# A change to a kernel

A Trainium2 kernel in raw Bass. Each change is traced through the code before it is run; then its result is given, and at the end why.

## The inputs

From the reference program:

~~~python
kernel_name = 'mk_adaln_d1_jaxref_r8_9622e4'
~~~

The reference program's inputs, by name, type and shape:

~~~text
L0_attn_input: float32 [8, 512, 128]
L0_attn_qkv: float32 [128, 3, 16, 64]
L0_attn_q_bias: float32 [16, 64]
L0_attn_positional: float32 [32, 16, 64]
L0_attn_out_kernel: float32 [1024, 128]
L0_attn_out_bias: float32 [128]
L0_ffn_Wg: float32 [128, 16]
L0_ffn_bg: float32 [16]
L0_ffn_W1: float32 [16, 128, 512]
L0_ffn_b1: float32 [16, 512]
L0_ffn_W2: float32 [16, 512, 128]
L0_ffn_b2: float32 [16, 128]
L0_c: float32 [8, 128]
L0_wmod: float32 [128, 768]
~~~

## The kernel

This version passes the check below. Parts that the changes do not touch are left out, as marked.

~~~python
from contextlib import ExitStack
import numpy as np
import concourse.bass as bass
from concourse import mybir
F32 = mybir.dt.float32
F32R = mybir.dt.float32r
BF16 = mybir.dt.bfloat16
U32 = mybir.dt.uint32
ALU = mybir.AluOpType
ACT = mybir.ActivationFunctionType
AX = mybir.AxisListType
P = 128
B, S, D = 8, 512, 128
HEADS, HD, FREQS = 16, 64, 32
PAIRS = HEADS // 2
NJ = B * PAIRS
TILES = B * S // P
QT = S // P
E, FF = 16, 512
CAP = B * S // E
NB = FF // P
# ... lines 22 to 27 left out
WP = 2 * P + P
RW = 3 * D + 1
NOWHERE = 8 * B * S
GW = [S, 384, 384]
NSLOT = 5
EARLY = 3
# ... lines 34 to 47 stand in the diff
    ctx = ExitStack()
    with ctx:
        def sb(name, shape, dt=F32):
            return ctx.enter_context(nc.sbuf_tensor(name, shape, dt))
# ... lines 52 to 54 left out
        modb = sb("modb", [P, B, 3, D])
        whi = sb("whi", [P, PAIRS, WP], F32R)
        wlo = sb("wlo", [P, PAIRS, WP], F32R)
        wvhi = sb("wvhi", [P, HEADS * HD], F32R)
        wvlo = sb("wvlo", [P, HEADS * HD], F32R)
        raw = sb("raw", [P, PAIRS * WALL + HEADS * HD])
        wall = raw[:, 0:PAIRS * WALL].rearrange("p (a w) -> p a w", a=PAIRS)
        wv = raw[:, PAIRS * WALL:]
        wohi = sb("wohi", [P, PAIRS, D], F32R)
        wolo = sb("wolo", [P, PAIRS, D], F32R)
        wmod = sb("wmod", [P, 6, D])
# ... lines 66 to 77 left out
        silu = sb("silu", [P, 4, B])
        mrow = sb("mrow", [B, 3, D])
        gtmp = sb("gtmp", [P, 2, B])
        modT = sb("modT", [P, 5, B])
# ... lines 82 to 86 left out
        hn = sb("hn", [P, S])
        vhi = sb("vhi", [P, S], F32R)
        vlo = sb("vlo", [P, S], F32R)
# ... lines 90 to 96 left out
        fill = sb("fill", [P, RW])
        h2T = sb("h2T", [P, S])
        wgc = sb("wgc", [P, B, 2 * E])
        c0 = sb("c0", [P, B, E])
        bga = sb("bga", [P, B])
        xh = sb("xh", [P, QT, D])
        xn = sb("xn", [P, QT, D])
# ... lines 104 to 118 left out
        v = sb("v", [P, 2, QT, S])
        srow = sb("srow", [P, 4, S])
        nmax = sb("nmax", [P, 2, 8])
# ... lines 122 to 128 stand in the diff
        w2 = prob[:, :, :, :].rearrange("p a b w -> p (a b w)")[:, 0:8 * NB * D] \
            .rearrange("p (r n d) -> p r n d", r=8, n=NB)
        w1hi, w1lo = (t[:, :, :].rearrange("p a w -> p (a w)")[:, 0:2 * NB * P]
                      .rearrange("p (i n d) -> p i n d", i=2, n=NB) for t in (whi, wlo))
# ... lines 133 to 141 left out
        h2hi, h2lo = (t[:, :].rearrange("p (t d) -> p t d", d=D) for t in (vhi, vlo))
        yidx = sb("yidx", [P, 4, ST], U32)
        bank = [ctx.enter_context(nc.psum_tensor(f"bank{i}", [P, 512], F32)) for i in range(8)]
        scb, trb, prb, otb, opb = bank[0:2], bank[2:4], bank[4:6], bank[6], bank[7]
        free = [*trb, *prb, *scb]
        xtb = prb[1]
# ... lines 148 to 158 stand in the diff
        class Chain:
            def __init__(self, eng, semaphore):
                self.eng, self.sem, self.n = eng, semaphore, 0
# ... lines 162 to 165 left out
        def wait(eng, name, value):
            if value > 0:
                eng.wait_ge(s[name], value)
        def waits(eng, *pairs):
            for name, value in pairs:
                wait(eng, name, value)
# ... lines 172 to 178 left out
        def g_of(tile, a0, a1):
            return tile[:, a0:a1, 0:2 * P].rearrange("p a (h c) -> p a h c", h=2)[:, :, :, HD:P]
        def g_mm(a0, a1):
            i = a0 // 4
            into = (scb[1] if a0 == 0 else trb[0], opb)[i]
            return into[:, (a0 - 4 * i) * P:(a1 - 4 * i) * P].rearrange("p (a h w) -> p a h w", h=2, w=HD)
        def b_mm(a0):
            return (prb[1] if a0 == 0 else otb)[HD:P, 480:496].rearrange("p (h a) -> p h a", h=2)
# ... lines 187 to 192 stand in the diff
        @block.sync
        def _(sp):
            sp.dma_start(x[:, 0:2, :], x_d[:, 0:2, :]).then_inc(s["x0"], 16)
# ... lines 196 to 198 left out
            sp.dma_start(h2T[HD:P, :], ktab_d).then_inc(s["ktab"], 16)
            sp.dma_start(consts[:, 512:], consts_d[:, 128:]).then_inc(s["consts"], 16)
            for h in range(2):
                sp.dma_start(kx[HD:P, h, :], ktab_d[:, 0:P]).then_inc(s["kxt"], 16)
# ... lines 203 to 213 left out
            def load_w1(e, slot):
                sp.dma_start(w1[:, slot, :, :], w1_d[e].rearrange("p (n d) -> p n d", n=NB))\
                    .then_inc(s[f"w{slot}"], 16)
# ... lines 217 to 219 left out
            def rows(e):
                sp.dma_start(slots[:, e % NSLOT, :, :], xbuf.rearrange("(e t p) w -> e p t w", p=P, t=ST)[e])\
                    .then_inc(s[f"xl{e % NSLOT}"], 16)
            def rows_of(e):
                return xbuf.rearrange("(e t p) w -> e p t w", p=P, t=ST)[e]
            def early_rows(e):
# ... lines 226 to 260 stand in the diff
                p = b - 1
# ... lines 262 to 267 stand in the diff
                early_rows(e)
            sp.wait_ge(s["pv"], NJ)
            sp.dma_start(iota, iota_d.to_broadcast([P, EARLY * CAP])).then_inc(s["iota"], 16)
# ... lines 271 to 275 left out
            sp.dma_start(b2, b2_d.rearrange("(a e) d -> a e d", a=1).to_broadcast([P, E, D])).then_inc(s["b2"], 16)
# ... lines 277 to 282 left out
            for e in range(E - NSLOT):
                if e < E - 8:
                    sp.wait_ge(s["ym"], ST * (e + 1))
                    load_w1(e + 8, e)
                    load_w2(e + 8, e)
                sp.wait_ge(s["y"], ST * (e + 1))
                rows(e + NSLOT)
        @block.gpsimd
        def _(gp):
# ... lines 292 to 298 stand in the diff
            last_token, last_row = gp.alloc_register("last_token"), gp.alloc_register("last_row")
            gp.reg_mov(last_token, B * S - 1)
            gp.reg_mov(last_row, E * CAP - 1)
# ... lines 302 to 304 left out
            gp.wait_ge(s["va0"], 1)
            gp.tensor_tensor(rstd[:, 0, 2:QT], vare[:, 0, 2:QT], mhalf[:, 2:QT], ALU.pow).then_inc(s["rs0"], 1)
            gp.wait_ge(s["va1"], 1)
            gp.tensor_tensor(rstd[:, 0, 0:2], vare[:, 0, 0:2], mhalf[:, 0:2], ALU.pow).then_inc(s["rs1"], 1)
# ... lines 309 to 318 left out
                    gp.tensor_copy(whi[q_cols(a0, a1, h)], wall[q_raw(a0, a1, h)]).then_inc(s["whp"], 1)
            def high_wk(a0, a1):
                gp.tensor_copy(whi[:, a0:a1, 2 * P:3 * P], wall[:, a0:a1, P:2 * P]).then_inc(s["whp"], 1)
# ... lines 322 to 327 left out
                gp.tensor_tensor(wvlo[:, half], wv[:, half], wvhi[:, half], ALU.subtract).then_inc(s["wv"], 1)
            def split_wv():
                half = slice(S, 2 * S)
                gp.tensor_copy(wvhi[:, half], wv[:, half]).then_inc(s["wv"], 1)
# ... lines 332 to 334 left out
                gp.tensor_copy(wohi[:, :, :], wo).then_inc(s["wos"], 1)
                gp.wait_ge(s["wos"], 1)
                gp.tensor_tensor(wolo[:, :, :], wo, wohi[:, :, :], ALU.subtract).then_inc(s["wos"], 1)
# ... lines 338 to 341 left out
            def copy(n, i):
                half = n & 1
                waits(gp, ("pch", 1), ("vhi", n + 1), ("vlo", n + 1))
                there, here = ((hhi, vhi), (hlo, vlo))[i]
                gp.tensor_copy(there[:, bass.ds(half, 1), :].rearrange("p a s -> p (a s)"), here[:, :])\
                    .then_inc(s["hld"], 1)
            def low(n):
                gp.wait_ge(s["vhi"], n + 1)
                gp.tensor_tensor(vlo[:, :], hn[:, :], vhi[:, :], ALU.subtract).then_inc(s["vlo"], 1)
            def biased(b):
                waits(gp, ("xtl", 16 * b), ("bga", 1))
# ... lines 353 to 359 stand in the diff
                gp.tensor_tensor(row[:, :, 0:D], row[:, :, 0:D], one(modb, p, 0).to_broadcast([P, QT, D]), ALU.add)\
                    .then_inc(s["h2"], 1)
            def modulate_last():
                for i in range(2):
                    there, n = row[:, 2 * i:2 * i + 2, 0:D], B + i
                    gp.wait_ge(s["xh"], n)
                    gp.tensor_tensor(there, xh[:, 2 * i:2 * i + 2, :], one(modb, B - 1, 1).to_broadcast([P, 2, D]),
                                     ALU.mult).then_inc(s["h2a"], 1)
                    gp.wait_ge(s["h2a"], n)
                    gp.tensor_tensor(there, there, one(modb, B - 1, 0).to_broadcast([P, 2, D]), ALU.add)\
# ... lines 370 to 376 stand in the diff
                waits(gp, ("filled", 64), ("gg", b), ("h2", b), ("thr", b), ("idx", b), ("x2st", 16 * b))
                for t in tiles:
                    gp.indirect_dma_start(out=xbuf, out_offset=bass.IndirectOffsetOnAxis(ap=sidx[:, t:t + 1], axis=0),
                                          in_=row[:, t, :], in_offset=None,
                                          bounds_check=last_row, oob_is_err=False).then_inc(s["scat"], 16)
            def low_q(j, h):
                waits(gp, ("pch", 1), ("qh", 2 * j + h + 1))
# ... lines 384 to 393 stand in the diff
                    j = 8 * b + a
                    if j > 0:
                        low_q(j, 1)
                    if first and a < 2:
                        (split_wv, split_wo)[a]()
                    if first and a in (1, 2):
                        copy(0, a - 1)
                    if first and a == 2:
                        high_wq(4, PAIRS)
                        high_wk(4, PAIRS)
                        low_wk(4, PAIRS, "whp", 4)
                    if first and a == 3:
                        low_wq(4, PAIRS, 0, "whp", 2)
                        low_wq(4, PAIRS, 1, "whp", 3)
                    if not last:
                        if a == 1:
                            root(0, b + 2)
                        if a in (5, 6):
                            copy(b + 1, a - 5)
                    if last and a == PAIRS - 2:
                        biased(B)
                    if not first:
                        if a == 0:
                            biased(b)
                        if a == 4:
                            modulate(b)
                        if a == 5:
                            gated(b)
                        if a == 6:
                            scatter(b, (0, 1))
                        if a == 7:
                            scatter(b, (2, 3))
                    if not last and a == 4:
                        low(b + 1)
                    divide(j, a % 2, 0)
                    if not first and a == 2:
                        root(1, b)
                    if not (last and a == PAIRS - 1):
                        low_q(j + 1, 0)
                    if last and a == PAIRS - 1:
                        gp.wait_ge(s["scat"], 64 * b)
                    else:
                        divide(j, a % 2, 1, *([("scat", 64 * b)] if a == 7 and not first else []))
            waits(gp, ("kt", 2), ("flp", 2), ("klt", 1))
            gp.tensor_tensor(klo[HD:P, 1, :], h2T[HD:P, :], khi[HD:P, 1, :], ALU.subtract).then_inc(s["klp"], 1)
# ... lines 439 to 471 left out
        def _(act):
# ... lines 473 to 524 left out
                act.activation(v[:, g, t, :], source[:, :], ACT.Copy).then_inc(s["ve"], tiles)
# ... lines 526 to 542 left out
            def exps(j, par, k):
                h, q = k // QT, ORDER[k % QT]
                act.wait_ge(s["tt"], 8 * j + k + 1)
# ... lines 546 to 556 stand in the diff
                act.activation(ohi[:, :], otb[:, :], ACT.Copy, scale=C_QKV * C_OUT).then_inc(s["oe"], 1)
            def token_rows(b):
                act.wait_ge(s["t_a"], b)
                wait(act, "scat", 64 * (b - 1))
                act.activation(row[:, :, D:2 * D], xtb[:, :].rearrange("p (t d) -> p t d", t=QT), ACT.Copy)\
                    .then_inc(s["x2"], 1)
            def xhat_last():
                act.wait_ge(s["x2"], B)
                act.wait_ge(s["nmr"], 1)
                for i in range(2):
                    for q in (2 * i, 2 * i + 1):
                        end = act.activation(xh[:, q, :], row[:, q, D:2 * D], ACT.Identity, bias=vare[:, 1, q:q + 1],
# ... lines 569 to 578 left out
            def gated_last():
                act.wait_ge(s["gate"], B)
                for t in range(QT):
                    end = act.activation(row[:, t, 2 * D:3 * D], modb[:, B - 1, 2, :], ACT.Copy,
                                         scale=rsm[:, 2, t:t + 1])
                end.then_inc(s["gg"], 1)
            def gates(b):
                act.wait_ge(s["lm"], b)
                act.activation(lgt[:, 2, :], lgt[:, 1, :], ACT.Exp).then_inc(s["lex"], 1)
            def turn(b, first, last):
                for a in range(PAIRS):
                    step(8 * b + a, a % 2, b, a, first, last)
            def step(j, par, b, a, first, last):
                before, after = not (first and a == 0), not (last and a == PAIRS - 1)
                high_q(j, 1)
                if not before:
# ... lines 595 to 605 stand in the diff
                        second_step(k)
# ... lines 607 to 613 stand in the diff
                        high(b + 1)
                    if k == 6 and a == 1 and not first:
                        token_rows(b)
                    if after and k == 5:
# ... lines 618 to 630 left out
            def high_wq(a0, a1, h):
                act.activation(whi[q_cols(a0, a1, h)], wall[q_raw(a0, a1, h)], ACT.Copy).then_inc(s["fhi"], 1)
# ... lines 633 to 637 left out
            batches(turn)
            def high_w1(r, landed):
# ... lines 640 to 646 stand in the diff
                act.wait_ge(s["pv"], NJ + i)
                act.activation(ohi[:, half], half_o[i][:, half], ACT.Copy, scale=C_QKV * C_OUT).then_inc(s["oe"], 1)
            token_rows(B)
            xhat_last()
            gates(B)
# ... lines 652 to 659 left out
            for g in range(E // 8):
                for r in range(8):
                    e, par = 8 * g + r, r % 2
                    for n in range(NB):
                        act.wait_ge(s["hm"], NB * e + n + 1)
                        act.activation(hid[:, par, n, :], bank[2 + n][:, 0:CAP], ACT.Relu,
                                       bias=smallT[:, bass.ds(16 + NB * e + n, 1)]).then_inc(s["hr"], 1)
# ... lines 667 to 671 left out
        def _(pe):
# ... lines 673 to 771 left out
            def scores(j, k):
# ... lines 773 to 779 left out
                if k % QT == 0:
                    if k == 0 or j in (0, NJ - 1):
                        pe.wait_ge(s["kl"], 2 * j + h + 1)
                wait(pe, "tt", 8 * j + k - 1)
# ... lines 784 to 786 left out
                else:
                    for i, (a, b) in enumerate(((qhi, khi), (qhi, klo), (qlo, khi))):
# ... lines 789 to 795 stand in the diff
                    else:
# ... lines 797 to 822 stand in the diff
                for i, (w, o) in enumerate(((wohi, ohi), (wohi, olo), (wolo, ohi))):
                    last = pe.matmul(opb[:, :], w[:, a, :], o[:, :], start=(a == 0 and i == 0),
                                     stop=(a == PAIRS - 1 and i == 2))
                last.then_inc(s["op"], 1)
            def turn_a(b):
                pe.wait_ge(s["x2t"], b)
                for q in range(QT):
                    last = pe.transpose(xtb[:, q * P:(q + 1) * P], h2T[:, q * P:(q + 1) * P], ident)
                last.then_inc(s["t_a"], 1)
# ... lines 832 to 865 left out
            def turn(b, first, last):
                for a in range(PAIRS):
                    step(8 * b + a, a % 2, b, a, first, last)
# ... lines 869 to 890 left out
            def step(j, par, b, a, first, last):
                before, after = not (first and a == 0), not (last and a == PAIRS - 1)
# ... lines 893 to 895 left out
                for k in range(8):
                    if k == 4 and a == 3 and first:
# ... lines 898 to 900 left out
                        pe.wait_ge(s["wlq"], 4)
                        pe.wait_ge(s["wlo_k"], 2)
                    if k == 4 and before and after:
                        project_q(j + 1, n, m, 0)
                    scores(j, k)
                    if k == 4 and a == 0 and first:
                        pe.wait_ge(s["whi"], 1)
                        pe.wait_ge(s["wlo"], 1)
                        pe.wait_ge(s["wlq"], 2)
# ... lines 910 to 916 stand in the diff
                            pe.wait_ge(s["vlo"], b + 2)
                        if first and a == 1:
                            pe.wait_ge(s["wv"], 3)
# ... lines 920 to 922 left out
                    if first and (a, k) == (2, 2):
                        pe.wait_ge(s["wos"], 2)
                        pe.wait_ge(s["wlo"], 2)
# ... lines 926 to 935 left out
                    if (a, k) == (5, 4) and first:
                        pe.wait_ge(s["ve"], j + 4)
                        column_sums()
                    if k == 5 and after:
                        project_k(j + 1, n, m)
                    if not before:
                        first_step(k)
                    if first and (a, k) == (1, 7):
                        pe.wait_ge(s["misc"], 48)
# ... lines 945 to 951 stand in the diff
                    if a in (1, 3, 4, 5) and not first:
                        pe.wait_ge(s[("x2", None, "le", "lge", "prx")[a - 1]], b)
                    if first and a == 5:
                        pe.wait_ge(s["wgc"], 2)
                    project_q(j + 1, n, m, 1, 8 * B if last and V_OF[a][0] else j + 4 if before else 2)
            pe.wait_ge(s["kxt"], 32)
            pe.wait_ge(s["klt"], 1)
            def fill_in(n):
                for _ in range(n):
                    pe.matmul(prb[0][:, :], wohi[:, 0, :], wohi[:, 0:4, :].rearrange("p a d -> p (a d)"),
# ... lines 962 to 971 stand in the diff
                for k in range(2 * i + 2):
                    c0_, c1_ = max(k * P, i * S // 2), (i + 1) * S // 2
                    for h in range(2):
# ... lines 975 to 981 stand in the diff
                half = slice(i * S // 2, (i + 1) * S // 2)
                if i:
                    fill_in(2)
                pe.wait_ge(s["ol"], NJ + i)
                for n, (w, o) in enumerate(((wohi, ohi), (wohi, olo), (wolo, ohi))):
                    end = pe.matmul(opb[:, half], w[:, PAIRS - 1, :], o[:, half], start=False, stop=(i == 1 and n == 2))
            end.then_inc(s["op"], 1)
# ... lines 989 to 1024 left out
            def hidden(e, r):
                pe.wait_ge(s["w1l"], e + 1)
                pe.wait_ge(s["xl"], e + 1)
                par = r % 2
# ... lines 1029 to 1072 left out
        def _(dve):
            link = Chain(dve, s["dch"])
            dve.memset(ones16[:, :], 1.0).then_inc(s["zero"], 1)
            link(dve.memset(fill[:, :], 0.0))
            dve.memset(fill[:, RW - 1:RW], float(NOWHERE)).then_inc(s["zero"], 1)
            def stats_of(i, q, source):
                return dve.bn_stats(stats[:, i, q, :], source)
            def aggregate(i, n):
                for q in range(QT):
# ... lines 1082 to 1088 stand in the diff
            def stats1(n, tiles=range(QT)):
# ... lines 1090 to 1097 stand in the diff
                    end = dve.tensor_scalar(xn[:, q, :], x_of(n, q), mom[:, 0, q, 0:1], rstd[:, 0, q:q + 1],
                                            ALU.subtract, ALU.mult)
                if q == QT - 1:
                    end.then_inc(s["xn"], 1)
# ... lines 1102 to 1117 stand in the diff
                dve.wait_ge(s[ready], 1)
                for q in (q0, q0 + 1):
# ... lines 1120 to 1127 stand in the diff
            def low_g(a0, a1, source, after, name):
                dve.wait_ge(s[source], after)
                dve.tensor_tensor(g_of(wlo, a0, a1), g_mm(a0, a1), g_of(whi, a0, a1), ALU.subtract)\
                    .then_inc(s[name], 1)
            first_xhat(2, "rs0", "xn0")
            first_xhat(0, "rs1", "xn")
            low_g(0, 1, "fhi", 3, "flo")
            dve.wait_ge(s["vh0"], 1)
# ... lines 1136 to 1143 left out
            dve.tensor_tensor(vlo[:, 0:2 * P], hn[:, 0:2 * P], vhi[:, 0:2 * P], ALU.subtract).then_inc(s["vlo"], 1)
            dve.wait_ge(s["kt"], 1)
            dve.tensor_tensor(klo[HD:P, 0, :], h2T[HD:P, :], khi[HD:P, 0, :], ALU.subtract).then_inc(s["klt"], 1)
            def late_columns():
                dve.wait_ge(s["mod_mm"], 2)
                dve.tensor_copy(modT[:, 2, :], trb[1][:, 0:B])
                dve.tensor_scalar(modT[:, 3, :], trb[1][:, B:2 * B], 1.0, None, ALU.add)
                dve.tensor_copy(modT[:, 4, :], trb[1][:, 2 * B:3 * B]).then_inc(s["modR"], 1)
            def scores(j, par, k):
                q = ORDER[k % QT]
                w = P * (q + 1)
                waits(dve, ("consts", 16), ("sc", 8 * j + k + 1), ("ex", 8 * j + k - 3))
# ... lines 1156 to 1165 stand in the diff
            def evac_q(j, a, h):
                dve.wait_ge(s["qp"], 2 * j + h + 1)
                dve.scalar_tensor_tensor(qx[:, h, :], prb[h][:, :], qbias[:, h, a:a + 1], qtab,
                                         ALU.add, ALU.mult).then_inc(s["qe"], 1)
            def low_k(j, h):
                source = opb if j == 0 else prb[0]
                dve.wait_ge(s["ke"], 2 * j + h + 1)
                dve.scalar_tensor_tensor(klo[0:HD, h, :], source[h * HD:(h + 1) * HD, :], C_QKV, khi[0:HD, h, :],
                                         ALU.mult, ALU.subtract).then_inc(s["kl"], 1)
# ... lines 1175 to 1183 left out
            def residual_half(i):
# ... lines 1185 to 1187 left out
                dve.scalar_tensor_tensor(h2T[:, half], opb[:, half], modT[:, 4, B - 1:B], h2T[:, half],
                                         ALU.mult, ALU.add).then_inc(s["x2t"], 1)
            def residual(b):
                dve.wait_ge(s["gates"], 2)
                dve.wait_ge(s["xtb"], b)
                dve.wait_ge(s["op"], 8 * b)
                dve.scalar_tensor_tensor(h2T[:, :], opb[:, :], modT[:, 4, b - 1:b], h2T[:, :], ALU.mult, ALU.add)\
                    .then_inc(s["x2t"], 1)
            def stats2(b, tiles=range(QT)):
                dve.wait_ge(s["x2"], b)
# ... lines 1198 to 1212 stand in the diff
            def xhat2(b, tiles=range(QT)):
                dve.wait_ge(s["rs2"], b)
                for q in tiles:
                    end = dve.tensor_scalar(xh[:, q, :], row[:, q, D:2 * D], mom[:, 1, q, 0:1],
                                            rstd[:, 1, q:q + 1], ALU.subtract, ALU.mult)
                if q == QT - 1:
                    end.then_inc(s["xh"], 1)
# ... lines 1220 to 1266 left out
                dve.tensor_copy(row[:, :, 3 * D:RW], token[:, (B - 1) * QT:B * QT][:, :, None]).then_inc(s["thr"], 1)
            def one_of(e, q):
                source = where if e == 0 else tmp2
# ... lines 1270 to 1281 left out
                dve.tensor_copy(sidx[:, :], tmp2).then_inc(s["idx"], 1)
# ... lines 1283 to 1304 left out
                dve.tensor_scalar(bga[:, :], modT[:, 4, :], bo[:, 0:1], None, ALU.mult).then_inc(s["bga"], 1)
# ... lines 1306 to 1308 left out
                    dve.tensor_copy(upper16[:, :], upper).then_inc(s["zero"], 1)
# ... lines 1310 to 1318 left out
                    dve.scalar_tensor_tensor(g_, sign, -1.0, size, ALU.add, ALU.mult).then_inc(s["gates"], 1)
# ... lines 1320 to 1362 left out
            def turn(b, first, last):
                for a in range(PAIRS):
                    step(8 * b + a, a % 2, b, a, first, last)
            def step(j, par, b, a, first, last):
                before, after = not (first and a == 0), not (last and a == PAIRS - 1)
                for k in range(8):
                    if k == 4 and before and after:
# ... lines 1370 to 1376 stand in the diff
                        low_k(j, 1)
                    if not before:
                        first_step(k)
                    if first and (a, k) == (1, 3):
                        low_g(4, PAIRS, "whi", 2, "wlo")
                    if first and (a, k) == (6, 5):
                        dve.tensor_scalar(base[:, :], desc, -float(CAP), float(E * CAP), ALU.mult, ALU.add)\
                            .then_inc(s["zero"], 1)
# ... lines 1385 to 1423 left out
                dve.tensor_copy(mrow[:, :, :].rearrange("p a d -> p (a d)"), otb[0:B, 0:3 * D]).then_inc(s["mev"], 1)
# ... lines 1425 to 1442 left out
            def divide_last():
                dve.wait_ge(s["rc"], 2 * NJ)
                for q in range(QT):
                    part = prob[:, 1, 1, QOFF[q]:QOFF[q] + P * (q + 1)]
                    end = dve.tensor_scalar(part, part, rsum[:, 1, 4 + q:5 + q], None, ALU.mult)
                end.then_inc(s["nml"], 1)
# ... lines 1449 to 1455 stand in the diff
                low_o_half(i)
            for i in range(2):
# ... lines 1458 to 1574 left out
~~~

## The check

Each version is built for the chip and then run in the instruction-level simulator with its race detector on. The run must end, and the outputs must be finite and agree with the reference within bounds. A version can fail by a data race, a semaphore race, a deadlock, NaN or inf, wrong values, a read of memory that it has not written, or a refusal by the build. The simulator fills memory that was never written with NaN and refuses most reads of bytes that still belong to an earlier tile.

## Change 1, to the kernel above

~~~diff
--- before.py
+++ after.py
@@ -34,14 +34,18 @@
 LAGGING = 5
 GROUPS = [[(q, 0) for q in range(4)], [(q, 1) for q in range(1, 4)], [(2, 2), (3, 2), (3, 3)]]
 QOFF = [0, 128, 384, 768]
-KOFF = [0, 512, 896, 1152]
+ROFF = [None, 0, 384, 640]
+TOP = QT - 1
+PAIRED = [[(0, 0), (1, 0), (2, 0)], [(1, 1), (2, 1), (2, 2)]]
+LOFF = [0, 384, 640]
+QUAD = 32
 PW = 1280
 V_FIRST = [(0, 0), (0, 3), (0, 1), (0, 2)]
 V_OF = [(0, 0, 3)] + [(0, 1, t) for t in range(4)] + [(1, 0, t) for t in range(3)]
 WALL = 3 * P + 2 * FREQS
 KLO = 1
 XHAT_FIRST = [(2, 1), (2, 3), (2, 6), (3, 2)]
-TURN = [0, 1, 2, 3, 4, 5]
+TURN = [0, 1, 2, 4]
 ORDER = [3, 2, 1, 0]
 def program(nc, x_d, xt_d, wall_d, wv_d, cols_d, wo_d, bo_d, wg_d, bg_d, w1_d, w2_d, b2_d, wmod_d,
             consts_d, ktab_d, iota_d, out_d):
@@ -122,7 +126,9 @@
         sums = sb("sums", [P, 2, 8])
         rsum = sb("rsum", [P, 2, 8])
         prob = sb("prob", [P, 2, 2, PW])
-        pt = sb("pt", [P, 2, PW])
+        pt = sb("pt", [P, 2, 2 * 3 * P])
+        quads = [raw[:, 8 * NB * D:8 * NB * D + S], wmod[:, 0:4, :].rearrange("p a d -> p (a d)")]
+        top = sb("top", [P, 3, S])
         ohi = sb("ohi", [P, S], F32R)
         olo = sb("olo", [P, S], F32R)
         w1 = raw[:, 0:8 * NB * D].rearrange("p (r n d) -> p r n d", r=8, n=NB)
@@ -148,11 +154,12 @@
         half_o = [otb, scb[1]]
         V_INTO = [opb, prb[1], trb[0], trb[1]]
         xbuf = nc.dram_tensor("xbuf", [E * CAP, RW], F32).ap()
+        moved = nc.dram_tensor("moved", [2, P, S], F32).ap()
         mod_dram = nc.dram_tensor("mod_rows", [B, 3 * D], F32).ap()
         names = ("ident vd consts open small wall0 wall1 wall2 w_v ktab kxt wlq x0 x1 wmod wmodb misc b2 wo zero "
-                 "e_silu silu wg_mm bias klt klp flp x0b xr st0 rst0 va0 rs0 xn0 t_x0 hn0 vh0 ql0 whp modR xtl xtb bga scr csum wgc fhi flo whi wlo wlo_k mod_mm modT mev mrow modb gates "
-                 "st1 st2 rst1 rs1 xn t_x hn vhi vlo hld wv qh ql kl kt wos ol x2t t_a t_s nmr "
-                 "sc tt ex rc nm tr evA evB pv oe qp qe kp ke vp ve op "
+                 "e_silu silu wg_mm bias klt klp flp x0b xr va0 rs0 xn0 t_x0 hn0 vh0 ql0 whp modR xtl xtb bga scr csum wgc fhi flo whi wlo wlo_k mod_mm modT mev mrow modb gates "
+                 "rst1 rs1 xn t_x hn vhi vlo hld wv qh ql kl kt wos ol x2t t_a t_s nmr "
+                 "sc tt ex rc nm nt tq put got tr evA evB pv oe qp qe kp ke vp ve op "
                  "dch pch va1 va2 x2 rst2 rs2 xh h2a h2 lt le lg lge lm lex oh gate gg pre prx idx scat filled x2st "
                  "xlh iota oneh h2h h2l lim nml tok xl0 xl1 xl2 xl3 xl4 thr w0 w1 w2 w3 w4 w5 w6 w7 w1h w1l tx xt xl hm hr ym y yi ysc0 ysc1 ysc2 ysc3").split()
         s = {n: sem("s_" + n) for n in names}
@@ -187,6 +194,12 @@
         def one(tile, b, *rest):
             return tile[(slice(None), bass.ds(b, 1)) + rest]
         lmax, esum, gate, emax, where, late, tmp1, tmp2 = (rsm[:, i, :] for i in range(8))
+        def top_of(par, h):
+            return top[:, 2 if h else par, :]
+        def group_last(h, g):
+            return top[:, 1 + h, :] if g == 0 else pt[:, h, ROFF[g]:ROFF[g] + GW[g]]
+        def rows_last(h, k, c0, c1):
+            return top[:, 1 + h, c0:c1] if k == 0 else pt[:, h, ROFF[k] + c0 - k * P:ROFF[k] + c1 - k * P]
         def down_bank(e, t):
             return bank[0] if e >= E - 2 and t == ST - 1 else bank[6 + e % 2]
         block = ctx.enter_context(nc.Block())
@@ -226,35 +239,6 @@
                 sp.dma_start(slots[:, e, :, 0:D], rows_of(e)[:, :, 0:D]).then_inc(s["xlh"], 16)
             def other_columns(e):
                 sp.dma_start(slots[:, e, :, D:RW], rows_of(e)[:, :, D:RW]).then_inc(s[f"xl{e}"], 16)
-            def turn(b, first, last):
-                if first:
-                    sp.wait_ge(s["klt"], 1)
-                    sp.wait_ge(s["klp"], 1)
-                    xt_of(0)
-                    sp.wait_ge(s["gates"], 2)
-                    sp.dma_start(mod_dram, mrow[:, :, :].rearrange("p a d -> p (a d)")).then_inc(s["mrow"], 16)
-                    sp.wait_ge(s["mrow"], 16)
-                    sp.dma_start(modb[:, :, :, :].rearrange("p b a d -> p (b a d)"),
-                                 mod_dram.rearrange("(o b) w -> o (b w)", o=1).to_broadcast([P, B * 3 * D]))\
-                        .then_inc(s["modb"], 16)
-                    sp.wait_ge(s["zero"], 2)
-                    for q in range(4):
-                        sp.dma_start(xbuf.rearrange("(p r) w -> p r w", p=P)[:, 8 * q:8 * q + 8, :],
-                                     fill[:, None, :].to_broadcast([P, 8, RW])).then_inc(s["filled"], 16)
-                    sp.wait_ge(s["flo"], 1)
-                    sp.wait_ge(s["flp"], 2)
-                    sp.wait_ge(s["wlo_k"], 2)
-                    sp.wait_ge(s["wlo"], 2)
-                    sp.wait_ge(s["wlq"], 4)
-                    sp.wait_ge(s["wv"], 3)
-                    sp.wait_ge(s["wg_mm"], 6)
-                    sp.wait_ge(s["vp"], 5)
-                    for e in range(8):
-                        load_w1(e, e)
-                else:
-                    store(b)
-                    sp.wait_ge(s["lt"], b)
-                    xt_of(b)
             def xt_of(n):
                 sp.dma_start(h2T[:, :], xt_d[:, n * S:(n + 1) * S]).then_inc(s["xtl"], 16)
             def store(b):
@@ -262,6 +246,66 @@
                 sp.wait_ge(s["x2"], b)
                 sp.dma_start(out_v[:, bass.ds(p, 1), :, :].rearrange("p a t d -> p (a t) d"),
                              row[:, :, D:2 * D]).then_inc(s["x2st"], 16)
+            def move_quads(j, par, h):
+                sp.wait_ge(s["tq"], 2 * j + h + 1)
+                wait(sp, "got", 32 * j)
+                sp.dma_start(moved[h], quads[h]).then_inc(s["put"], 16)
+                sp.wait_ge(s["put"], 16 * (2 * j + h + 1))
+                wait(sp, "pv", j - 1 + h)
+                sp.dma_start(top_of(par, h).rearrange("p (i w) -> p i w", i=4),
+                             moved[h].rearrange("(i k) (c w) -> (k c) i w", i=4, c=4)).then_inc(s["got"], 16)
+            def open_rows(r0, r1):
+                for r in range(r0, r1):
+                    sp.dma_start(xbuf.rearrange("(p r) w -> p r w", p=P)[:, r:r + 1, :],
+                                 fill[:, None, :]).then_inc(s["filled"], 16)
+            def mod_rows():
+                sp.wait_ge(s["gates"], 2)
+                sp.dma_start(mod_dram, mrow[:, :, :].rearrange("p a d -> p (a d)")).then_inc(s["mrow"], 16)
+            def mod_spread(n):
+                sp.wait_ge(s["mrow"], 16)
+                sp.dma_start(modb[:, n, :, :].rearrange("p a d -> p (a d)"),
+                             mod_dram[n:n + 1, :].to_broadcast([P, 3 * D])).then_inc(s["modb"], 16)
+            def weights_free():
+                sp.wait_ge(s["flo"], 1)
+                sp.wait_ge(s["flp"], 2)
+                sp.wait_ge(s["wlo_k"], 2)
+                sp.wait_ge(s["wlo"], 2)
+                sp.wait_ge(s["wlq"], 4)
+                sp.wait_ge(s["wv"], 3)
+                sp.wait_ge(s["wg_mm"], 6)
+                sp.wait_ge(s["vp"], 5)
+            def between(b, a):
+                if b == 0 and a in (2, 3, 4):
+                    open_rows(4 * (a - 2), 4 * (a - 1))
+                if (b, a) == (0, 5):
+                    mod_rows()
+                if (b, a) == (0, 6):
+                    for n in range(4):
+                        mod_spread(n)
+                if (b, a) == (0, 7):
+                    for n in range(4, B):
+                        mod_spread(n)
+                if b == 1 and a < 5:
+                    open_rows(12 + 4 * a, 16 + 4 * a)
+                if b > 0 and a == 1:
+                    store(b)
+                if b > 0 and a == 3:
+                    sp.wait_ge(s["lt"], b)
+                    xt_of(b)
+                if (b, a) == (2, 0):
+                    weights_free()
+                if b == 2:
+                    load_w1(a, a)
+            sp.wait_ge(s["klt"], 1)
+            sp.wait_ge(s["klp"], 1)
+            xt_of(0)
+            sp.wait_ge(s["zero"], 2)
+            def turn(b, first, last):
+                for a in range(PAIRS):
+                    if not (last and a == PAIRS - 1):
+                        move_quads(8 * b + a, a % 2, 0)
+                        move_quads(8 * b + a, a % 2, 1)
+                        between(b, a)
             batches(turn)
             sp.wait_ge(s["scat"], 64 * (B - 1))
             for e in range(EARLY):
@@ -292,7 +336,7 @@
             def root(i, n, added=False):
                 gp.wait_ge(s["pch"], 1)
                 if not added:
-                    gp.wait_ge(s[f"rst{i + 1}"], n)
+                    gp.wait_ge(s[f"rst{i + 1}"], n - 1 + i)
                     gp.tensor_scalar(vare[:, i, :], mom[:, i, :, 1], EPS, None, ALU.add).then_inc(s[f"va{i + 1}"], 1)
                 gp.wait_ge(s[f"va{i + 1}"], n)
                 gp.tensor_tensor(rstd[:, i, :], vare[:, i, :], mhalf[:, :], ALU.pow).then_inc(s[f"rs{i + 1}"], 1)
@@ -353,7 +397,7 @@
                 gp.tensor_scalar(h2T[:, :], h2T[:, :], bga[:, b - 1:b], None, ALU.add).then_inc(s["xtb"], 1)
             def modulate(b):
                 p = b - 1
-                waits(gp, ("modb", 16), ("xh", b))
+                waits(gp, ("modb", 16 * B), ("xh", b))
                 gp.tensor_tensor(row[:, :, 0:D], xh[:, :, :], one(modb, p, 1).to_broadcast([P, QT, D]), ALU.mult)\
                     .then_inc(s["h2a"], 1)
                 gp.wait_ge(s["h2a"], b)
@@ -370,7 +414,7 @@
                         .then_inc(s["h2"], 1)
             def gated(b):
                 p = b - 1
-                waits(gp, ("modb", 16), ("gate", b))
+                waits(gp, ("modb", 16 * B), ("gate", b))
                 gp.tensor_tensor(row[:, :, 2 * D:3 * D], rsm[:, 2, :, None].to_broadcast([P, QT, D]),
                                  one(modb, p, 2).to_broadcast([P, QT, D]), ALU.mult).then_inc(s["gg"], 1)
             def scatter(b, tiles):
@@ -384,10 +428,12 @@
                 gp.tensor_tensor(qlo[:, h, :], qx[:, h, P:S], qhi[:, h, :], ALU.subtract).then_inc(s["ql"], 1)
             def divide(j, par, h, *others):
                 waits(gp, ("pch", 1), ("rc", 2 * j + h + 1), *others)
-                for q in range(QT):
+                for q in (TOP, 2, 1, 0):
                     part = prob[:, par, h, QOFF[q]:QOFF[q] + P * (q + 1)]
                     end = gp.tensor_scalar(part, part, rsum[:, par, 4 * h + q:4 * h + q + 1], 1.0,
                                            ALU.mult, ALU.mult)
+                    if q == TOP:
+                        end.then_inc(s["nt"], 1)
                 end.then_inc(s["nm"], 1)
             def turn(b, first, last):
                 for a in range(PAIRS):
@@ -546,11 +592,15 @@
                 act.activation(prob[:, par, h, QOFF[q]:QOFF[q] + P * (q + 1)], srow[:, k % 4, 0:P * (q + 1)],
                                ACT.Exp, bias=nmax[:, par, k:k + 1], scale=-1.0,
                                accum_out=sums[:, par, 4 * h + q:4 * h + q + 1]).then_inc(s["ex"], 1)
-            def evac_pt(j, i, source=None):
-                act.wait_ge(s["tr"], 6 * j + i + 1)
+            def evac_pt(j, i):
+                act.wait_ge(s["tr"], 4 * j + i + 1)
+                h, g = divmod(i, 2)
+                act.activation(pt[:, h, LOFF[g]:LOFF[g] + 3 * P], trb[i % 2][:, 0:3 * P], ACT.Copy)\
+                    .then_inc(s["evB"], 1)
+            def evac_last(i, source):
+                act.wait_ge(s["tr"], 4 * (NJ - 1) + i + 1)
                 h, g = divmod(i, 3)
-                source = trb[i % 2] if source is None else source
-                act.activation(pt[:, h, KOFF[g]:KOFF[g] + GW[g]], source[:, 0:GW[g]], ACT.Copy)\
+                act.activation(group_last(h, g), source[:, 0:GW[g]], ACT.Copy)\
                     .then_inc(s["evB"], 1)
             def evac_o(j):
                 act.wait_ge(s["pv"], j + 1)
@@ -595,11 +645,11 @@
                     high_wv()
                     high_wq(1, 4, 1)
                 for k in range(8):
-                    if before and k in (4, 5):
-                        evac_pt(j - 1, k)
+                    if before and k == 5:
+                        evac_pt(j - 1, 3)
                     exps(j, par, k)
                     if before and k == 0:
-                        evac_pt(j - 1, 1)
+                        evac_pt(j - 1, 0)
                     if not before:
                         first_step(k)
                     if first and a == 1:
@@ -607,7 +657,7 @@
                     if before and k == 1 and not (last and V_OF[a][0]):
                         evac_v(j + 4, prb[1], *V_OF[a][1:])
                     if before and k in (2, 3):
-                        evac_pt(j - 1, k)
+                        evac_pt(j - 1, k - 1)
                     if k == 4 and a == (3 if first else 2) and not last:
                         normed(b + 1)
                     if k == 2 and a == 4 and not last:
@@ -640,7 +690,7 @@
                 act.wait_ge(s[f"w{r}"], landed)
                 act.activation(w1hi[:, r % 2, :, :], w1[:, r, :, :], ACT.Copy).then_inc(s["w1h"], 1)
             for i in (1, 3, 5):
-                evac_pt(NJ - 1, i, free[i])
+                evac_last(i, free[i])
             for i in range(2):
                 half = slice(i * S // 2, (i + 1) * S // 2)
                 high_w1(i, 16)
@@ -789,7 +839,7 @@
                         last = pe.matmul(out, a[:, h, (q - 1) * P:q * P], b[:, h, 0:P * (q + 1)],
                                          start=(i == 0), stop=(i == 2))
                 last.then_inc(s["sc"], 1)
-            def transpose_group(out, j, par, h, g):
+            def transpose_group(out, j, par, h, g, groups=PAIRED):
                 if g == 0:
                     if (j, h) == (NJ - 1, 1):
                         pe.wait_ge(s["nml"], 1)
@@ -797,26 +847,31 @@
                         pe.wait_ge(s["nm"], 2 * j + h + 1)
                 if j == 0 and g < 2:
                     pe.wait_ge(s[("vd", "ve")[g]], 2 + 2 * g)
-                for n, (q, k) in enumerate(GROUPS[g]):
+                for n, (q, k) in enumerate(groups[g]):
                     last = pe.transpose(out[:, n * P:(n + 1) * P],
                                         prob[:, par, h, QOFF[q] + k * P:QOFF[q] + (k + 1) * P], ident)
                 last.then_inc(s["tr"], 1)
             def transposes(j, par, h, g):
-                i = 3 * h + g
+                i = 2 * h + g
                 if i >= 2:
-                    n = i - 2
-                    pe.wait_ge(s["evA" if n < 1 else "evB"], j + 1 if n < 1 else 5 * j + n)
+                    pe.wait_ge(s["evB"], 4 * j + i - 1)
                 transpose_group(trb[i % 2], j, par, h, g)
-            def weighted(j, a, ve, by_dve=1):
-                pe.wait_ge(s["evA"], j + by_dve)
-                pe.wait_ge(s["evB"], 5 * j + 6 - by_dve)
+            def weighted(j, a, par, ve):
+                pe.wait_ge(s["evB"], 4 * (j + 1))
                 pe.wait_ge(s["ve"], ve)
                 wait(pe, "ol", j)
                 g, at = a // 4, a % 4 * P
+                for k in range(TOP):
+                    for h in range(2):
+                        pe.matmul(otb[h * HD:(h + 1) * HD, k * P:TOP * P], v[:, g, k, at + h * HD:at + (h + 1) * HD],
+                                  pt[:, h, LOFF[k]:LOFF[k] + (TOP - k) * P], start=(k == 0), stop=False)
+                pe.wait_ge(s["got"], 32 * (j + 1))
                 for k in range(QT):
                     for h in range(2):
-                        last = pe.matmul(otb[h * HD:(h + 1) * HD, k * P:S], v[:, g, k, at + h * HD:at + (h + 1) * HD],
-                                         pt[:, h, KOFF[k]:KOFF[k] + S - k * P], start=(k == 0), stop=(k == QT - 1))
+                        last = pe.matmul(otb[h * HD:(h + 1) * HD, TOP * P:S].rearrange("p (i w) -> p i w", w=QUAD),
+                                         v[:, g, k, at + h * HD:at + (h + 1) * HD],
+                                         top_of(par, h).rearrange("p (i n w) -> p n i w", i=4, n=QT)[:, k, :, :],
+                                         start=False, stop=(k == TOP))
                 last.then_inc(s["pv"], 1)
             def project_out(j, a):
                 pe.wait_ge(s["ol"], j + 1)
@@ -910,7 +965,7 @@
                         pe.wait_ge(s["wlo_k"], 1)
                         project_q(j + 1, n, m, 0)
                     if before and k in TURN:
-                        transposes(j - 1, 1 - par, *divmod(TURN.index(k), 3))
+                        transposes(j - 1, 1 - par, *divmod(TURN.index(k), 2))
                     if before and k == 1 and not (last and V_OF[a][0]):
                         pe.wait_ge(s["qe"], 2 * j + 2)
                         if a == 5:
@@ -945,7 +1000,7 @@
                         pe.wait_ge(s["mev"], 1)
                         pe.wait_ge(s["bias"], 4)
                     if k == 7 and before:
-                        weighted(j - 1, (a - 1) % PAIRS, 8 * b + 4 * ((a - 1) // 4) + 4)
+                        weighted(j - 1, (a - 1) % PAIRS, 1 - par, 8 * b + 4 * ((a - 1) // 4) + 4)
                 if after:
                     if a == (3 if first else 2) and not last:
                         pe.wait_ge(s["hn"], b + 2)
@@ -962,10 +1017,10 @@
                               start=True, stop=True)
             batches(turn)
             for i in range(6):
-                transpose_group(free[i], NJ - 1, 1, *divmod(i, 3))
+                transpose_group(free[i], NJ - 1, 1, *divmod(i, 3), GROUPS)
             project_out(NJ - 2, PAIRS - 2)
-            pe.wait_ge(s["evA"], NJ + 2)
-            pe.wait_ge(s["evB"], 5 * (NJ - 1) + 3)
+            pe.wait_ge(s["evA"], 3)
+            pe.wait_ge(s["evB"], 4 * (NJ - 1) + 3)
             pe.wait_ge(s["ve"], NJ)
             pe.wait_ge(s["ol"], NJ - 1)
             for i in range(2):
@@ -975,7 +1030,7 @@
                         at = (PAIRS - 1) % 4 * P + h * HD
                         last = pe.matmul(half_o[i][h * HD:(h + 1) * HD, c0_:c1_],
                                          v[:, (PAIRS - 1) // 4, k, at:at + HD],
-                                         pt[:, h, KOFF[k] + c0_ - k * P:KOFF[k] + c1_ - k * P],
+                                         rows_last(h, k, c0_, c1_),
                                          start=(k == 0), stop=(k == 2 * i + 1))
                 last.then_inc(s["pv"], 1)
             for i in range(2):
@@ -1082,7 +1137,7 @@
                     end = dve.bn_aggr(mom[:, i, q, :], stats[:, i, q, :])
                 end.then_inc(s[f"rst{i + 1}"], 1)
             def add_eps(i, n):
-                dve.wait_ge(s[f"rst{i + 1}"], n)
+                dve.wait_ge(s[f"rst{i + 1}"], n - 1 + i)
                 dve.tensor_scalar(vare[:, i, :], mom[:, i, :, 1], EPS, None, ALU.add).then_inc(s[f"va{i + 1}"], 1)
             def x_of(n, q):
                 return x[:, bass.ds(n * QT + q, 1), :].rearrange("p a d -> p (a d)")
@@ -1090,8 +1145,7 @@
                 for q in tiles:
                     end = stats_of(0, q, x_of(n, q))
                 if q == QT - 1:
-                    end.then_inc(s["st1"], 1)
-                    dve.wait_ge(s["st1"], n + 1)
+                    link(end)
             def xhat1(n, tiles=range(QT)):
                 dve.wait_ge(s["rs1"], n + 1)
                 for q in tiles:
@@ -1102,16 +1156,14 @@
             def low(n):
                 dve.wait_ge(s["vhi"], n + 1)
                 dve.tensor_tensor(vlo[:, :], hn[:, :], vhi[:, :], ALU.subtract).then_inc(s["vlo"], 1)
-            def first_stats(q0, landed, done, moments, ready):
+            def first_stats(q0, landed, ready):
                 dve.wait_ge(s[landed], 16)
                 for q in (q0, q0 + 1):
                     end = stats_of(0, q, x_of(0, q))
-                end.then_inc(s[done], 1)
-                dve.wait_ge(s[done], 1)
+                link(end)
                 for q in (q0, q0 + 1):
                     end = dve.bn_aggr(mom[:, 0, q, :], stats[:, 0, q, :])
-                end.then_inc(s[moments], 1)
-                dve.wait_ge(s[moments], 1)
+                link(end)
                 dve.tensor_scalar(vare[:, 0, q0:q0 + 2], mom[:, 0, q0:q0 + 2, 1], EPS, None, ALU.add)\
                     .then_inc(s[ready], 1)
             def first_xhat(q0, ready, done):
@@ -1120,8 +1172,8 @@
                     end = dve.tensor_scalar(xn[:, q, :], x_of(0, q), mom[:, 0, q, 0:1], rstd[:, 0, q:q + 1],
                                             ALU.subtract, ALU.mult)
                 end.then_inc(s[done], 1)
-            first_stats(2, "x0b", "st0", "rst0", "va0")
-            first_stats(0, "x0", "st1", "rst1", "va1")
+            first_stats(2, "x0b", "va0")
+            first_stats(0, "x0", "va1")
             dve.wait_ge(s["e_silu"], 2)
             link(dve.reciprocal(silu[:, 2, :], silu[:, 1, :]))
             dve.tensor_tensor(silu[:, 3, :], silu[:, 2, :], smallT[:, 8:16], ALU.mult).then_inc(s["silu"], 1)
@@ -1156,10 +1208,16 @@
                 dve.tensor_tensor_reduce(out=srow[:, k % 4, 0:w], in0=scb[k % 2][:, 0:w], in1=mask[:, S - w:S],
                                          scale=-1.0, scalar=BIG, op0=ALU.add, op1=ALU.min,
                                          accum_out=nmax[:, par, k:k + 1]).then_inc(s["tt"], 1)
-            def evac_pt(j, i=0, source=trb[0]):
-                dve.wait_ge(s["tr"], 6 * j + i + 1)
+            def transpose_top(j, par, h):
+                dve.wait_ge(s["nt"], 2 * j + h + 1)
+                wait(dve, "put", 16 * (2 * j + h - 1))
+                dve.transpose(quads[h].rearrange("p (c n w) -> p n c w", c=4, n=QT),
+                              prob[:, par, h, QOFF[TOP]:PW].rearrange("p (n k c) -> p n c k", n=QT, c=4))\
+                    .then_inc(s["tq"], 1)
+            def evac_last(i, source):
+                dve.wait_ge(s["tr"], 4 * (NJ - 1) + i + 1)
                 h, g = divmod(i, 3)
-                dve.tensor_copy(pt[:, h, KOFF[g]:KOFF[g] + GW[g]], source[:, 0:GW[g]]).then_inc(s["evA"], 1)
+                dve.tensor_copy(group_last(h, g), source[:, 0:GW[g]]).then_inc(s["evA"], 1)
             def recip(j, par, h):
                 dve.wait_ge(s["ex"], 8 * j + 4 * h + 4)
                 dve.reciprocal(rsum[:, par, 4 * h:4 * h + 4], sums[:, par, 4 * h:4 * h + 4]).then_inc(s["rc"], 1)
@@ -1198,15 +1256,13 @@
                 for q in tiles:
                     end = stats_of(1, q, row[:, q, D:2 * D])
                 if q == QT - 1:
-                    end.then_inc(s["st2"], 1)
-                    dve.wait_ge(s["st2"], b)
+                    link(end)
             def stats_last():
                 for i in range(2):
                     dve.wait_ge(s["t_s"], i + 1)
                     for q in (2 * i, 2 * i + 1):
                         end = stats_of(1, q, trb[i][:, q * P:(q + 1) * P])
-                end.then_inc(s["st2"], 1)
-                dve.wait_ge(s["st2"], B)
+                link(end)
             def mean_last():
                 dve.scalar_tensor_tensor(vare[:, 1, :], mom[:, 1, :, 0], -1.0, rstd[:, 1, :], ALU.mult, ALU.mult)\
                     .then_inc(s["nmr"], 1)
@@ -1370,7 +1426,9 @@
                         evac_q(j + 1, (a + 1) % PAIRS, 0)
                     scores(j, par, k)
                     if before and k == 0:
-                        evac_pt(j - 1)
+                        transpose_top(j - 1, 1 - par, 1)
+                    if after and k == 6:
+                        transpose_top(j, par, 0)
                     if k == 0 and not (first and a < 2):
                         low_o(j - 2)
                     if k == KLO and before:
@@ -1449,7 +1507,7 @@
             divide_last()
             low_o(NJ - 2)
             for i in (0, 2, 4):
-                evac_pt(NJ - 1, i, free[i])
+                evac_last(i, free[i])
             token_last()
             for i in range(2):
                 low_w1(i, i)
~~~

### Trace

1. Hunks in order.
- Constants: KOFF gives way to ROFF, TOP=3, PAIRED, LOFF, QUAD; TURN shrinks to [0,1,2,4].
- Buffers: pt becomes [P,2,768]; quads alias raw[4096:4608] and wmod[:,0:4]; top is [P,3,512]; DRAM moved is [2,P,S].
- Semaphores: st0, rst0, st1 and st2 go; nt, tq, put and got come.
- Helpers: top_of, group_last, rows_last.
- SP: turn is rewritten with move_quads, open_rows, mod_rows, mod_spread, weights_free and between.
- Pool: root waits n-1+i; modb waits 16*B; divide runs q=3 first and increments nt.
- ACT: evac_pt uses 4 groups per head pair; evac_last is new.
- PE: groups are PAIRED; weighted takes the top query tile from top; tail counts change.
- DVE: stats use link; transpose_top replaces the DVE evac_pt; evac_last is new.

2. Layout of the moved tile. The input view is "p (n k c) -> p n c k", so key = 128n+4k+c. Transposing 32x32 blocks puts query 32i+w, key (n,k,c) at quads partition 32i+k, column 128c+32n+w. The read "(i k) (c w) -> (k c) i w" puts it at top partition 4k+c, column 128i+32n+w. weighted reads "(i n w) -> n i w" at tile k and writes otb columns 384+32i+w. Keys and queries both land correctly. The widths agree: 4·32=128 output columns.

3. Lower tiles. LOFF = 0, 384, 640, and PAIRED[0] fills 384 columns (q 0,1,2 for key 0). PAIRED[1] fills 384 columns: (1,1),(2,1) at 384..639 and (2,2) at 640..767. weighted reads 384, 256 and 128 wide. That matches. The first matmul has start=True on columns 0:384 and clears the bits of the whole bank for its quadrants. The top matmuls with start=False then find clear bits at 384:512, overwrite at k=0 and accumulate afterwards. The two heads lie in different quadrants.

4. Counts of tr and evB. Each j now makes four transposes, so tr=4j+i+1 and evB=4j+4. transposes waits evB 4j+i-1: for i=2 this is 4j+1, the evacuation of trb[0]; for i=3 it is 4j+2. ACT evacuates at k=0,2,3,5 and PE transposes at 0,1,2,4, so there is no cycle. At the tail NJ-1=63: evB reaches 252, three more give 255, and PE waits 4*63+3=255. evA counts 3 and PE waits 3. These agree. In the tail, group_last(h,0) is top[:,1] or top[:,2]. top[:,1] last held j=61 and top[:,2] held j=62; the transposes of the tail follow weighted(62) on PE, so their tr counts order both copies.

5. Is quads or moved overwritten too early? transpose_top(j,h) waits put ≥ 16(2j+h-1), the full count after (j-1,h). The put for (j,h) waits got ≥ 32j, so both earlier reads of moved have landed. The read waits for its own put, 16(2j+h+1). For j=0, h=0 the waits are 1 on tq and 16 on put; for j=62, h=1 they are 126 and 2016. top[:,par] waits pv j-1, which is weighted(j-2); top[:,2] waits pv j, which is weighted(j-1). weighted(j) needs got 32(j+1), the total of both reads. No fault is found there.

6. Aliases. raw[4096:4608] is wv[:,512:1024], read by split_wv on Pool at a=0, before divide(0,0,0). transpose_top(0,0,0) waits nt 1 from that divide, which closes it for Pool. wmod's readers on PE are in lines left out; transpose_top(0,0,1) follows DVE scores(1,0), which waits sc 9, so PE work earlier than that is closed. The rest is not guessed at. DVE's recip placement before k=6 is also left out.

7. The SP stream. mod_spread issues 8 DMAs, total 128, and modulate waits 16*B=128. xt_of(b) keeps the xtl count: after batch b it is 16(b+1), and biased(b+1) needs that. store(b) gives x2st 16b before scatter(b) at a=6. These still match.

8. The fill of xbuf. The removed block made four DMAs of 8 rows each, `.then_inc(s["filled"], 16)`, total 64. Now open_rows makes one DMA per r: batch 0 at a=2,3,4 gives r 0..11 (192), and batch 1 at a=0..4 gives r 12..31 (another 320). The total is 512. What does the reader wait for? scatter still has `waits(gp, ("filled", 64), ...`; that line is outside every hunk. The value 64 corresponds to four of 32 DMAs and is reachable in batch 0.

9. Does something else order the fills before the scatter? scatter(1,(0,1)) is on Pool at j=14. Its other waits are gg 1, h2 1, thr 1, idx 1 and x2st 16. store(1) is issued at b=1, a=1, before the fills of r 20..31. The fills r 28..31 are issued after move_quads(12,1). SP never waits on filled. move_quads(13,·) waits on put, which counts another DMA; the Trainium skill's DMA page says DMAs on one queue are not ordered in completion. Even a queue order would not help, as the first consumer of got for j=13 is weighted(13) at j=14, k=7, and scatter(1) waits on nothing from it. So the indirect DMA writes xbuf rows while fill DMAs writing the same DRAM range have no edge to it. A late fill could replace a scattered row with zeros and NOWHERE.

10. The same wait may also be ambiguous as a semaphore matter, if some mix of the fill DMAs' partial increments can reach 64; that is not traced here. That would be a second reading of the same fault.

11. root(0,n) waits rst1 n-1: first_stats(0, ...) no longer increments rst1, so aggregate for n=1 gives 1 and root(0,2) waits 1. root(1,b) waits rst2 b. Both agree.

12. Weighing. The transposed path and its counts hold on the printed lines. The certain fault is the stale 64 against 512, which leaves most fills of xbuf unordered with the scatters. The forecast is a data race on xbuf in DRAM, with a semaphore-race report on filled as the nearest alternative; wrong values would come only after these.

Verdict before the run: it fails with a data race (chance of passing: 7 in 100).

### Result

The version failed with a data race.

~~~text
RaceCondition: Single-core race (core 0)
WRITE(xbuf) without proper synchronization with prior op WRITE(xbuf) that updates s_filled to 464, but this WRITE only waited on s_filled >= 448. Both are SDMA packets (numbered per (queue, engine) ring, over the whole run, in the order their producers registered them): prior is packets on HWDGE queue of SP (qSPDynamicHW) engines 0,1,2,3,4,5,6,7,8,9,10,11,12,13,14,15 (#110 on engine 0); current is packet #1 on SWDGE queue 0 (qPoolDynamic) engine 0: different DMA queues, and nothing but a waited semaphore orders packets across queues. Remedy: wait the earlier DMA's semaphore before issuing the  [cut]
Prior Instruction I-275 :  SP DMACopy out=[dt.float32@xbuf_set+10780:[[12320, 128], [1, 385]]] in=[dt.float32@fill_set:[[385, 128], [1, 385]]] queue=qSPDynamicHW mode=Copy oob_is_err=True cce_op=AluOpType.bypass single_packet=False ant_dge_precooked=True  update:S[s_filled]+=16
Current Instruction I-1361 :  PL DMACopy out=[dt.float32@xbuf_set:[[385, 4096], [1, 385]]] in=[dt.float32@row_set+385:[[1540, 128], [1, 385]], dt.uint32@sidx_set+1:[[4, 128], [1, 1]], R[Pool_last_row]] queue=qPoolDynamic mode=Copy oob_is_err=False cce_op=AluOpType.bypass single_packet=False ant_dge_precooked=False  update:S[s_scat]+=16
~~~

## Trying a fix

Steps 8 and 9 found it. Offset 10780 = 28*385 is the fill of r 28, the 29th increment, hence 464. The credited 448 covers only the 28 fills before it. Pool's scatter needs all 32 fills, 32*16 = 512, where it names 64.

~~~diff
--- before.py
+++ after.py
@@ -419,5 +419,5 @@
                                  one(modb, p, 2).to_broadcast([P, QT, D]), ALU.mult).then_inc(s["gg"], 1)
             def scatter(b, tiles):
-                waits(gp, ("filled", 64), ("gg", b), ("h2", b), ("thr", b), ("idx", b), ("x2st", 16 * b))
+                waits(gp, ("filled", 512), ("gg", b), ("h2", b), ("thr", b), ("idx", b), ("x2st", 16 * b))
                 for t in tiles:
                     gp.indirect_dma_start(out=xbuf, out_offset=bass.IndirectOffsetOnAxis(ap=sidx[:, t:t + 1], axis=0),
~~~

At 512 every fill has landed before any scatter is issued. The last fills go out on SP after move_quads(12, 1), which needs nothing from the first scatter at j = 14, so no cycle appears. The count equals the total, so partial increments cannot satisfy it. The remaining risk is a second fault after batch 1, in the loads of w1, the tail or a left-out wait. The printed counts there agree, so a pass is likely. Chance of passing: 84 in 100.

The patched version passed the check.

The pass confirms the count of 512 and the forecast that no cycle and no second fault would show; the patched version was not run on a chip. It cures the fault: no row is scattered until every fill has landed. It keeps the whole change and gives up only the overlap of the first scatter with late fills. No other printed wait names `filled`.

## Why change 1 failed

Only a waited semaphore orders DMAs across queues, as the DMA page and the message have it, so every fill must be covered by a wait that the scatter is behind. Where `filled` alone is to cover them, its count must be the sum of all the fills' increments. Before the change, four fills of 16 made exactly the 64 that `scatter` waits for, and that protected the rows. A chip could be harmed (not run): a late fill would overwrite a scattered row with zeros and `NOWHERE`.

The trace in hindsight. The forecast of a data race on `xbuf` was right, and steps 8 and 9 decided it.

Step 12 is false in "leaves most fills of xbuf unordered with the scatters". The message credits 448, that is 28 fills, leaving 4 of 32 unordered before the first scatter. The credit can come through j = 12's `got`, taken by `weighted(12)`, or through its `put`, on which `transpose_top(13, 1, 0)` waits; the message does not name the path. Step 9 had the right four late fills, but it set aside the moves on the ground that DMAs on one queue are not ordered in completion. The same DMA page makes the increment a strongly ordered write, so the full waited increment of a later DMA that uses all 16 engines does cover the fills issued before it. Step 9's other ground holds, since the message credits the scatter with nothing after j = 12's moves. Its `weighted(13)` is not the only consumer of j = 13's `got`, however: `move_quads(14, 0, 0)` on SP waits for the same count.

The patched version's pass also bears out, for the simulator only, step 5 on `quads`, `moved` and `top`, and settles there the doubts of step 6 on the aliases under `quads`. Step 6 rested partly on left-out lines: the PE readers of `wmod` and the placing of `recip`.

To carry over. When a change splits one group of DMAs into more, multiply the new DMA count by 16 and compare it with every consumer's wait. Where a wait is lower, find the DMAs that nothing else orders before the consumer; here they are those issued after the last transfer that it is ordered behind.
